# A change to a kernel

A Trainium2 kernel in raw Bass. Each change is traced through the code before it is run; then its result is given, and at the end why.

## The inputs

The reference program's inputs, by name, type and shape:

~~~text
x: float32 [32, 64, 512]
ctx_4096: float32 [32, 64, 512]
g_xattn: float32 [1]
g_ffn: float32 [1]
L0_xattn_Wq: float32 [4096, 512]
L0_xattn_Wk: float32 [1024, 512]
L0_xattn_Wv: float32 [1024, 512]
L0_xattn_Wd: float32 [512, 4096]
L0_ffn_qweight: int32 [512, 384]
L0_ffn_weight_scale: float32 [512, 1]
L0_ffn_weight_zero_point: float32 [512, 1]
L0_ffn_bias: float32 [512]
~~~

## The kernel

This version passes the check below. Parts that the changes do not touch are left out, as marked.

~~~python
from contextlib import ExitStack
import concourse.bass as bass
from concourse import mybir
F32 = mybir.dt.float32
F16 = mybir.dt.float16
I32 = mybir.dt.int32
ALU = mybir.AluOpType
ACT = mybir.ActivationFunctionType
AX = mybir.AxisListType
P = 128
B, S, D = 32, 64, 512
HEADS, GROUPS, DK = 32, 8, 128
HPG = HEADS // GROUPS
KC = D // P
TOKENS = B * S
BT = 512
BLOCKS = TOKENS // BT
TILES = BT // P
BPB = BT // S
# ... lines 20 to 26 stand in the diff
Q_SCALE = 2.0 ** -15
K_SCALE = 2.0 ** -20
P_SCALE = 2.0 ** 10
# ... lines 30 to 35 left out
def build(nc, x, ctxT, wqT, wkT, wvT, wdT, g_x, g_f, qw, w_scale, w_zero, bias, out):
    with ExitStack() as stack:
        def sb(name, shape, dt=F32):
            return stack.enter_context(nc.sbuf_tensor(name, shape, dt))
        def bank(name):
            return stack.enter_context(nc.psum_tensor(name, [P, BT], F32))
        def sem(name):
            return stack.enter_context(nc.semaphore(name))
        xacc = sb("xacc", [P, BLOCKS * TILES, D])
        xT = sb("xT", [P, 2, KC, TOKENS], F16)
        cT = sb("cT", [P, 2, KC, TOKENS], F16)
        raw_q = sb("raw_q", [P, HPG, KC, DK])
        raw_k = sb("raw_k", [P, KC, DK])
        raw_v = sb("raw_v", [P, KC, DK])
        raw_d = sb("raw_d", [P, HPG, D])
        wq = sb("wq", [P, 2, HPG, KC, DK], F16)
        wk = sb("wk", [P, 2, KC, DK], F16)
        wv = sb("wv", [P, 2, KC, DK], F16)
        wd = sb("wd", [P, 2, HPG, D], F16)
        q = sb("q", [P, 2, BPB, HPG, S], F16)
        k = sb("k", [P, 2, BT], F16)
        v_nat = sb("v_nat", [P, TILES, 2, DK], F16)
        v_dup = sb("v_dup", [P, 2, BPB, 2, DK], F16)
        sc = sb("sc", [P, PAIRS, BPB, S])
        pr = sb("pr", [P, PAIRS, BPB, 2, S], F16)
        pT = sb("pT", [P, BPB, HPG, S], F16)
        att = sb("att", [P, 2, HPG, BT], F16)
        shared = sb("shared", [P, 4096])
        c_raw = shared[:, :].rearrange("p (s n) -> p s n", s=2)
        ff_raw = shared[:, 0:1536].bitcast(I32).rearrange("p (c n) -> p c n", c=3)
# ... lines 66 to 74 stand in the diff
        row_sum = sb("row_sum", [P, PAIRS, BPB])
        row_inv = sb("row_inv", [P, PAIRS, BPB])
        gates = sb("gates", [P, 2])
        tg = sb("tg", [P, 2])
        tgy = sb("tgy", [P, 1])
        w_max = sb("w_max", [P, 4])
        w_all = sb("w_all", [P, 4])
        w_grd = sb("w_grd", [P, 4])
        w_pow = sb("w_pow", [P, 4])
        w_inv = sb("w_inv", [P, 4])
        w_mul = sb("w_mul", [P, 4])
# ... lines 86 to 94 left out
        c_mul = sb("c_mul", [P, BLOCKS])
        bn = sb("bn", [P, TILES, 6])
        mv = sb("mv", [P, TILES, 2])
# ... lines 98 to 100 left out
        rstd = sb("rstd", [P, TILES])
        x_sum = sb("x_sum", [P, BLOCKS * TILES])
        pa = [bank("pa0"), bank("pa1")]
        py = [bank("py0"), bank("py1")]
# ... lines 105 to 114 stand in the diff
        stored = sem("stored")
        const_0 = sem("const_0")
        const_ok = sem("const_ok")
        tanh_ok = sem("tanh_ok")
        tgy_ok = sem("tgy_ok")
        w_max_ok = sem("w_max_ok")
        w_max_seen = sem("w_max_seen")
        w_red_ok = sem("w_red_ok")
        w_grd_ok = sem("w_grd_ok")
        w_pow_ok = sem("w_pow_ok")
        w_inv_ok = sem("w_inv_ok")
        w_mul_ok = sem("w_mul_ok")
# ... lines 127 to 130 left out
        wk_hi, wk_lo = sem("wk_hi"), sem("wk_lo")
        wv_hi, wv_lo = sem("wv_hi"), sem("wv_lo")
        wd_hi, wd_lo = sem("wd_hi"), sem("wd_lo")
# ... lines 134 to 139 stand in the diff
        xn_ok = sem("xn_ok")
        x_hi, x_lo = sem("x_hi"), sem("x_lo")
        xT_mm = sem("xT_mm")
# ... lines 143 to 155 left out
        pT_mm, pT_ok = sem("pT_mm"), sem("pT_ok")
        av_mm, av_hi, av_lo = sem("av_mm"), sem("av_hi"), sem("av_lo")
        y_mm, y_ok = sem("y_mm"), sem("y_ok")
# ... lines 159 to 165 stand in the diff
        def groups(eng, step):
            for tb in range(BLOCKS):
                step(0, tb, True, False)
            with eng.Fori(1, GROUPS - 1) as g:
                for tb in range(BLOCKS):
                    step(g, tb, False, False)
            for tb in range(BLOCKS):
# ... lines 173 to 178 stand in the diff
        @block.sync
        def _(sp):
            def load_x(tb):
# ... lines 182 to 194 stand in the diff
                sp.wait_ge(v_hi, m + 1)
                sp.wait_ge(v_lo, m + 1)
                for half in range(2):
# ... lines 198 to 205 stand in the diff
            load_ctx(0)
            load_x(1)
            load_ctx(1)
            load_x(2)
            load_x(3)
            duplicate_v(0, 0)
            load_ctx(2)
            def step(g, tb, first, last):
                _, tbm, m = following(g, tb)
                if first and tb == 1:
                    load_ctx(3)
                if not last and tb == 0:
                    sp.wait_ge(wq_hi, 4 * (g + 1))
                    sp.wait_ge(wq_lo, 4 * (g + 1))
                    sp.wait_ge(wk_hi, g + 1)
# ... lines 221 to 233 stand in the diff
                    sp.dma_start(ff_rows[:, BIAS_ROW, :], bias.partition_broadcast(P)).then_inc(ff_ld, 16)
                if last and tb > 1:
                    store(tb - 2)
                if not (last and tb == BLOCKS - 1):
# ... lines 238 to 244 stand in the diff
            store(BLOCKS - 1)
            sp.wait_ge(stored, 16 * BLOCKS * TILES)
        @block.gpsimd
        def _(pool):
# ... lines 249 to 251 left out
            pool.affine_select(out=ident[:, :], in_=ident[:, :], compare_op=ALU.not_equal, fill=1.0, base=0,
                               pattern=[[-1, P]], channel_multiplier=1).then_inc(const_ok, 1)
            for half in range(2):
                pool.wait_ge(const_ok, half + 1)
                rows = mask[half * S:(half + 1) * S, 0, :]
                pool.affine_select(out=rows, in_=rows, compare_op=ALU.is_ge, fill=MASKED, base=0,
                                   pattern=[[-1, S]], channel_multiplier=1).then_inc(const_ok, 1)
            def reduce_ctx(tb):
# ... lines 260 to 283 stand in the diff
                        pool.wait_ge(row_ok, 3)
                    pool.wait_ge(xn_ok, BLOCKS * TILES + t + 1)
                    pool.tensor_tensor(xacc[:, t, :], xacc[:, t, :], ff_rows[:, BIAS_ROW, :],
                                       ALU.add).then_inc(xb_ok, 1)
# ... lines 288 to 290 left out
        def _(act):
            def split_ctx(tb):
                act.wait_ge(c_ld[tb], 16)
# ... lines 294 to 306 stand in the diff
            def split_wd(g):
                wait(act, y_mm, 16 * g)
                for h in range(HPG):
                    act.activation(wd[:, HI, h, :], raw_d[:, h, :], ACT.Copy, scale=w_mul[:, 3:4]).then_inc(wd_hi, 1)
            def q_part(m, h):
                act.wait_ge(q_mm, 4 * m + h + 1)
                act.activation(q[:, HI, :, h, :], pa[h % 2][:, :].rearrange("p (b s) -> p b s", b=BPB), ACT.Copy,
                               scale=Q_SCALE).then_inc(q_hi, 1)
            def k_part(m):
                act.wait_ge(k_mm, m + 1)
                act.activation(k[:, HI, :], pa[0][:, :], ACT.Copy, scale=K_SCALE).then_inc(k_hi, 1)
            def v_part(m, par):
                act.wait_ge(v_mm, m + 1)
                wait(act, v_dup_ld[1 - par], 32 * (m + par))
                act.activation(v_nat[:, :, HI, :], pa[1][:, :].rearrange("p (t n) -> p t n", t=TILES), ACT.Copy,
# ... lines 322 to 329 stand in the diff
                at = t % (BLOCKS * TILES) * P
                act.copy(xT[:, :, :, at:at + P],
                         av[t % 2][:, :].bitcast(F16).rearrange("p (c k n) -> p c k n", c=2, k=KC)).then_inc(xT_ok, 1)
# ... lines 333 to 335 left out
            def p_part(n, p):
                act.wait_ge(norm_ok, 2 * n + p + 1)
                act.copy(pr[:, p, :, HI, :], sc[:, p, :, :]).then_inc(p_hi, 1)
            def p_transposed(n, p):
                act.wait_ge(pT_mm, 2 * n + p + 1)
                act.copy(pT[:, :, 2 * p:2 * p + 2, :],
                         pp[:, :].bitcast(F16).rearrange("p (b e s) -> p b e s", b=BPB, e=2)).then_inc(pT_ok, 1)
            def av_part(n, j):
                act.wait_ge(av_mm, 4 * n + j + 1)
                for bb in range(2):
                    at = (2 * j + bb) * S
                    last = act.activation(att[:, HI, :, at:at + S],
# ... lines 348 to 360 stand in the diff
                        split_wq(g, h)
# ... lines 362 to 387 stand in the diff
                ahead = not (last and tb == BLOCKS - 1)
                reweigh = tb == 2 and not last
                ln = (tb + 2) * TILES if first and tb < 2 else (BLOCKS + tb - 1) * TILES if last and tb > 0 else None
                if ahead:
                    q_part(m, 0)
                exp(n, 0)
                if tb == 0:
                    if not first:
                        act.wait_ge(wd_ld, 16 * (g + 1))
                    split_wd(g)
                if ahead:
# ... lines 399 to 409 stand in the diff
                if ahead:
# ... lines 411 to 434 stand in the diff
                dve.wait_ge(red_ok, count)
                dve.tensor_scalar(guarded[:, cols], raw[:, cols], 1e-30, None, ALU.max).then_inc(grd_ok, 1)
                dve.wait_ge(grd_ok, count)
                dve.tensor_scalar(pow2[:, cols].bitcast(I32), guarded[:, cols].bitcast(I32), EXPONENT, None,
                                  ALU.bitwise_and).then_inc(pow_ok, 1)
                dve.wait_ge(pow_ok, count)
                dve.reciprocal(inverse[:, cols], pow2[:, cols]).then_inc(inv_ok_, 1)
                dve.wait_ge(inv_ok_, count)
                dve.tensor_scalar(factor[:, cols], inverse[:, cols], W_SCALE, None, ALU.mult).then_inc(mul_ok, 1)
            def ctx_max(tb):
# ... lines 445 to 464 stand in the diff
                                         raw_d[:, :, :].rearrange("p h n -> p (h n)"))):
                    if i not in which:
                        continue
                    if i == 3:
# ... lines 469 to 481 stand in the diff
                    dve.tensor_copy(w_now[:, :], w_prod[:, :]).then_inc(w_now_ok, 1)
                    dve.wait_ge(w_now_ok, g + 1)
                dve.tensor_scalar(f_score[:, cols], c_pow[:, cols], w_now[:, 0:1], SCORE_UNSCALE,
                                  ALU.mult, ALU.mult).then_inc(f_ok, 1)
                wait(dve, y_ok, 16 * g)
                dve.tensor_scalar(f_y[:, cols], c_pow[:, cols], w_now[:, 1:2], tgy[:, 0:1],
                                  ALU.mult, ALU.mult).then_inc(f_ok, 1)
                dve.wait_ge(f_ok, count)
            def lo_part(out, in0, scale, hi, done):
                dve.scalar_tensor_tensor(out=out, in0=in0, scalar=scale, in1=hi,
                                         op0=ALU.mult, op1=ALU.subtract).then_inc(done, 1)
            def split_wq(g, h):
                dve.wait_ge(wq_hi, 4 * g + h + 1)
                lo_part(wq[:, LO, h, :, :], raw_q[:, h, :, :], w_mul[:, 0:1], wq[:, HI, h, :, :], wq_lo)
# ... lines 496 to 505 left out
            def q_part(m, h):
                dve.wait_ge(q_hi, 4 * m + h + 1)
                lo_part(q[:, LO, :, h, :], pa[h % 2][:, :].rearrange("p (b s) -> p b s", b=BPB), Q_SCALE,
                        q[:, HI, :, h, :], q_lo)
# ... lines 510 to 516 left out
            def scores(n, tb, p):
                dve.wait_ge(s_mm, 2 * n + p + 1)
                dve.scalar_tensor_tensor(out=sc[:, p, :, :], in0=ps[:, :].rearrange("p (b s) -> p b s", b=BPB),
                                         scalar=f_score[:, tb:tb + 1], in1=mask[:, :, :].to_broadcast([P, BPB, S]),
                                         op0=ALU.mult, op1=ALU.add).then_inc(s_masked, 1)
# ... lines 522 to 524 left out
                dve.tensor_tensor(sc[:, p, :, :], sc[:, p, :, :],
                                  row_max[:, p, :].unsqueeze(2).to_broadcast([P, BPB, S]),
                                  ALU.subtract).then_inc(shifted, 1)
            def normalise(n, p):
                dve.wait_ge(exp_ok, 2 * n + p + 1)
                dve.tensor_reduce(row_sum[:, p, :], sc[:, p, :, :], AX.X, ALU.add).then_inc(sum_ok, 1)
# ... lines 531 to 533 left out
                dve.scalar_tensor_tensor(out=sc[:, p, :, :], in0=sc[:, p, :, :], scalar=P_SCALE,
                                         in1=row_inv[:, p, :].unsqueeze(2).to_broadcast([P, BPB, S]),
                                         op0=ALU.mult, op1=ALU.mult).then_inc(norm_ok, 1)
            def p_part(n, p):
                dve.wait_ge(p_hi, 2 * n + p + 1)
                dve.tensor_tensor(pr[:, p, :, LO, :], sc[:, p, :, :], pr[:, p, :, HI, :],
                                  ALU.subtract).then_inc(p_lo, 1)
            def av_part(n, j):
                dve.wait_ge(av_hi, 4 * n + j + 1)
                for bb in range(2):
                    at = (2 * j + bb) * S
                    last = dve.scalar_tensor_tensor(
                        out=att[:, LO, :, at:at + S],
                        in0=av[j % 2][:, bb * 256:(bb + 1) * 256].rearrange("p (h s) -> p h s", h=HPG),
                        scalar=AV_SCALE, in1=att[:, HI, :, at:at + S], op0=ALU.mult, op1=ALU.subtract)
                last.then_inc(av_lo, 1)
            def y_part(n, tb, j):
                dve.wait_ge(y_mm, 4 * n + j + 1)
# ... lines 552 to 565 stand in the diff
                dve.wait_ge(mv_ok, TILES * (call + 1))
                count = 13 * call
                def chained(ins):
                    nonlocal count
                    count += 1
                    ins.then_inc(rs_ok, 1)
                    dve.wait_ge(rs_ok, count)
                chained(dve.tensor_scalar(var_e[:, :], mv[:, :, 1], LN_EPS, None, ALU.add))
                chained(dve.tensor_scalar(rs[:, 4, :].bitcast(I32), var_e[:, :].bitcast(I32), 1, None,
                                          ALU.logical_shift_right))
                chained(dve.tensor_scalar(rs[:, 0, :].bitcast(I32), rs[:, 4, :].bitcast(I32), -1.0, float(RSQRT_MAGIC),
                                          ALU.mult, ALU.add))
                for i in range(3):
                    y = rs[:, i, :]
                    chained(dve.tensor_tensor(rs_t[:, 0, :], y, y, ALU.mult))
                    chained(dve.scalar_tensor_tensor(out=rs_t[:, 1, :], in0=rs_t[:, 0, :], scalar=-0.5, in1=var_e[:, :],
                                                     op0=ALU.mult, op1=ALU.mult))
# ... lines 583 to 596 stand in the diff
                for j, (word, shift) in enumerate(((0, 0), (0, 6), (1, 0), (2, 0))):
                    dve.tensor_scalar(xn[:, j % 2, :].bitcast(I32), ff_raw[:, word, :], shift, 63,
                                      ALU.logical_shift_right, ALU.bitwise_and).then_inc(ffw_int, 1)
                    dve.wait_ge(ffw_int, j + 1)
                    dve.tensor_copy(ff_w[:, j, :], xn[:, j % 2, :].bitcast(I32)).then_inc(ffw_ok, 1)
                dve.tensor_scalar(ff_rows[:, ZERO_ROW, :], ff_rows[:, ZERO_ROW, :], -1.0, None,
                                  ALU.mult).then_inc(row_ok, 1)
                dve.tensor_scalar(ff_rows[:, SCALE_ROW, :], ff_rows[:, SCALE_ROW, :], tg[:, 1:2], 1.0 / XN_SCALE,
# ... lines 605 to 644 stand in the diff
                ahead = not (last and tb == BLOCKS - 1)
                reweigh = tb == 2 and not last
                ln = (tb + 2) * TILES if first and tb < 2 else (BLOCKS + tb - 1) * TILES if last and tb > 0 else None
                if first:
                    if tb == 0:
                        dve.wait_ge(const_ok, 3)
                    unscale(g, slice(tb, tb + 1), 2 * (tb + 1))
                elif tb == 0:
                    unscale(g, slice(0, BLOCKS), 2 * BLOCKS + 2 * g)
                scores(n, tb, 0)
                if ahead:
                    q_part(m, 0)
                scores(n, tb, 1)
# ... lines 658 to 700 stand in the diff
                            split_wq(g + 1, 2 * j)
                            split_wq(g + 1, 2 * j + 1)
# ... lines 703 to 716 stand in the diff
            def product(out, stationary, moving, count):
                for i in range(count):
                    for a, b in PASSES:
                        last = pe.matmul(out, stationary(a, i), moving(b, i),
                                         start=(i == 0 and (a, b) == PASSES[0]),
                                         stop=(i == count - 1 and (a, b) == PASSES[-1]))
                return last
            def q_unit(gm, tbm, m, h, in_first):
                pe.wait_ge(wq_hi, 4 * gm + h + 1)
                pe.wait_ge(wq_lo, 4 * gm + h + 1)
                if h == 0:
                    if in_first:
                        pe.wait_ge(xT_ok, TILES * (tbm + 1))
                    wait(pe, k_hi, m)
                    wait(pe, k_lo, m)
                elif h == 1:
                    wait(pe, v_hi, m)
                    wait(pe, v_lo, m)
# ... lines 735 to 737 left out
                product(pa[h % 2][:, :], lambda a, i: wq[:, a, h, i, :], lambda b, i: xT[:, b, i, toks(tbm)],
                        KC).then_inc(q_mm, 1)
            def k_unit(gm, tbm, m, in_first):
                pe.wait_ge(wk_hi, gm + 1)
# ... lines 742 to 748 stand in the diff
                        KC).then_inc(k_mm, 1)
            def v_unit(gm, tbm, m, tiles):
# ... lines 751 to 755 left out
                for t in tiles:
                    at = tbm * BT + t * P
                    last = product(pa[1][:, t * P:(t + 1) * P], lambda a, i: cT[:, a, i, at:at + P],
                                   lambda b, i: wv[:, b, i, :], KC)
                if TILES - 1 in tiles:
                    last.then_inc(v_mm, 1)
            def score_unit(n, p):
# ... lines 763 to 767 left out
                wait(pe, s_masked, 2 * n + p)
# ... lines 769 to 775 left out
            def p_transpose(n, p):
                pe.wait_ge(p_hi, 2 * n + p + 1)
                pe.wait_ge(p_lo, 2 * n + p + 1)
                wait(pe, pT_ok, 2 * n + p)
# ... lines 780 to 784 left out
            def av_unit(n, par, j):
# ... lines 786 to 788 left out
                wait(pe, av_hi, 4 * n + j - 1)
                wait(pe, av_lo, 4 * n + j - 1)
# ... lines 791 to 797 left out
            def y_unit(g, n, j):
# ... lines 799 to 803 left out
                wait(pe, y_ok, 4 * n + j - 1)
                product(py[j % 2][:, :], lambda a, h: att[:, a, h, j * P:(j + 1) * P],
                        lambda b, h: wd[:, b, h, :], HPG).then_inc(y_mm, 1)
            def ln_transpose(t, av_before):
                pe.wait_ge(x_hi, t + 1)
                pe.wait_ge(x_lo, t + 1)
                wait(pe, xT_ok, t - 1)
                wait(pe, av_hi, av_before)
                wait(pe, av_lo, av_before)
                bank16 = av[t % 2][:, :].bitcast(F16)
# ... lines 814 to 822 stand in the diff
            def ffn_unit(t, y_before):
                if t == 0:
                    pe.wait_ge(ffw_ok, 4)
                pe.wait_ge(xT_ok, BLOCKS * TILES + t + 1)
                if t % TILES < 2:
                    pe.wait_ge(y_ok, y_before)
                wait(pe, f_zero, t - 1)
                for i in range(KC):
                    for a in (HI, LO):
                        last = pe.matmul(py[t % 2][:, :], xT[:, a, i, t * P:(t + 1) * P], ff_w[:, i, :],
                                         start=(i == 0 and a == HI), stop=(i == KC - 1 and a == LO))
# ... lines 834 to 845 left out
            def step(g, tb, first, last):
                n = 4 * g + tb
                gm, tbm, m = following(g, tb)
                ahead = not (last and tb == BLOCKS - 1)
                in_first = first and tbm > 0
                ln = (tb + 2) * TILES if first and tb < 2 else (BLOCKS + tb - 1) * TILES if last and tb > 0 else None
# ... lines 852 to 878 left out
                if ffn:
                    pe.wait_ge(f_zero, (tb - 1) * TILES)
# ... lines 881 to 927 left out
~~~

## The check

Each version is built for the chip and then run in the instruction-level simulator with its race detector on. The run must end, and the outputs must be finite and agree with the reference within bounds. A version can fail by a data race, a semaphore race, a deadlock, NaN or inf, wrong values, a read of memory that it has not written, or a refusal by the build. The simulator fills memory that was never written with NaN and refuses most reads of bytes that still belong to an earlier tile. The race detector takes semaphore waits and drains, with what follows from them, as order. Queue order serves between TensorE's matmuls and transposes, except in the row-tile case below; on another engine it does not order a compute instruction's write after an earlier compute instruction's read, whatever the distance. It also counts as data races, when nothing orders them, two engines on one PSUM bank and 32-partition quadrant, reads included; two matmuls from different row tiles of one tiling mode into one bank and quadrant; and two Pool instructions in which different Q7 cores both read or both write the same 16 partitions, the cores being counted from each operand's start partition. A wait on an engine's compute instruction covers its earlier compute instructions. Most reads of SBUF or PSUM bytes last written under another tensor's name are refused, padding included.

## Change 1, to the kernel above

~~~diff
--- before.py
+++ after.py
@@ -20,7 +20,8 @@
 PAIRS = HPG // 2
 HI, LO = 0, 1
 PASSES = ((HI, HI), (HI, LO), (LO, HI))
-UNITS = 10
+SLOTS = 3
+FFN_POOL_TILES = 2 * TILES
 LN_EPS = 1e-5
 XN_SCALE = 2.0 ** 8
 W_SCALE = 2.0 ** 12
@@ -66,9 +67,9 @@
         ff_w = shared[:, 1536:2560].bitcast(F16).rearrange("p (j n) -> p j n", j=4)
         ff_rows = shared[:, 2560:4096].rearrange("p (r n) -> p r n", r=3)
         ZERO_ROW, SCALE_ROW, BIAS_ROW = range(3)
-        xn = sb("xn", [P, 2, D])
-        xs = sb("xs", [P, 2, D])
-        xh = sb("xh", [P, 2, 2, D], F16)
+        xn = sb("xn", [P, SLOTS, D])
+        xh = sb("xh", [P, SLOTS, 2, D], F16)
+        xs = [raw_k[:, :, :].rearrange("p k n -> p (k n)"), raw_v[:, :, :].rearrange("p k n -> p (k n)")]
         ident = sb("ident", [P, P], F16)
         mask = sb("mask", [P, 1, S])
         row_max = sb("row_max", [P, PAIRS, BPB])
@@ -105,10 +106,12 @@
         av = [bank("av0"), bank("av1")]
         ps = bank("ps")
         pp = bank("pp")
+        x0_ld = [sem(f"x0_ld{i}") for i in range(TILES)]
         x_ld = [sem(f"x_ld{i}") for i in range(BLOCKS)]
         c_ld = [sem(f"c_ld{i}") for i in range(BLOCKS)]
         g_ld = sem("g_ld")
-        wqkv_ld = sem("wqkv_ld")
+        wq_ld = sem("wq_ld")
+        wkv_ld = sem("wkv_ld")
         wd_ld = sem("wd_ld")
         ff_ld = sem("ff_ld")
         v_dup_ld = [sem("v_dup_ld0"), sem("v_dup_ld1")]
@@ -134,6 +137,7 @@
         c_max_ok, c_red_ok, c_grd_ok, c_pow_ok, c_inv_ok, c_mul_ok = [
             sem(s) for s in ("c_max_ok", "c_red_ok", "c_grd_ok", "c_pow_ok", "c_inv_ok", "c_mul_ok")]
         c_hi, c_lo = sem("c_hi"), sem("c_lo")
+        c_scaled = sem("c_scaled")
         bn_ok = sem("bn_ok")
         mv_ok = sem("mv_ok")
         rs_ok = sem("rs_ok")
@@ -159,7 +163,8 @@
         ffw_int, ffw_ok = sem("ffw_int"), sem("ffw_ok")
         row_ok = sem("row_ok")
         f_mm = sem("f_mm")
-        f_zero, f_scaled, xb_ok, f_out = sem("f_zero"), sem("f_scaled"), sem("xb_ok"), sem("f_out")
+        f_zero, f_scaled, xb_ok = sem("f_zero"), sem("f_scaled"), sem("xb_ok")
+        out_pool, out_dve = sem("out_pool"), sem("out_dve")
         def wait(eng, s, count):
             if not isinstance(count, int) or count > 0:
                 eng.wait_ge(s, count)
@@ -173,6 +178,8 @@
                 step(GROUPS - 1, tb, False, True)
         def following(g, tb):
             return (g, tb + 1, 4 * g + tb + 1) if tb + 1 < BLOCKS else (g + 1, 0, 4 * g + BLOCKS)
+        def scales(g):
+            return g + 2
         def toks(tb):
             return slice(tb * BT, (tb + 1) * BT)
         block = stack.enter_context(nc.Block())
@@ -182,13 +189,14 @@
                 sp.dma_start(xacc[:, tb * TILES:(tb + 1) * TILES, :],
                              x[tb * TILES:(tb + 1) * TILES].rearrange("t p d -> p t d")).then_inc(x_ld[tb], 16)
             def load_ctx(tb):
-                wait(sp, c_hi, tb - 1)
-                wait(sp, c_lo, tb - 1)
+                wait(sp, c_scaled, tb - 1)
+                wait(sp, c_lo, 4 * (tb - 1))
                 sp.dma_start(c_raw[:, tb % 2, :], ctxT[tb]).then_inc(c_ld[tb], 16)
-            def load_qkv(g):
-                sp.dma_start(raw_k[:, :, :], wkT[g].rearrange("p (k n) -> p k n", k=KC)).then_inc(wqkv_ld, 16)
-                sp.dma_start(raw_q[:, :, :, :], wqT[g].rearrange("p (h k n) -> p h k n", h=HPG, k=KC)).then_inc(wqkv_ld, 16)
-                sp.dma_start(raw_v[:, :, :], wvT[g].rearrange("p (k n) -> p k n", k=KC)).then_inc(wqkv_ld, 16)
+            def load_q(g):
+                sp.dma_start(raw_q[:, :, :, :], wqT[g].rearrange("p (h k n) -> p h k n", h=HPG, k=KC)).then_inc(wq_ld, 16)
+            def load_kv(g):
+                sp.dma_start(raw_k[:, :, :], wkT[g].rearrange("p (k n) -> p k n", k=KC)).then_inc(wkv_ld, 16)
+                sp.dma_start(raw_v[:, :, :], wvT[g].rearrange("p (k n) -> p k n", k=KC)).then_inc(wkv_ld, 16)
             def load_d(g):
                 sp.dma_start(raw_d[:, :, :], wdT[g].rearrange("p (h n) -> p h n", h=HPG)).then_inc(wd_ld, 16)
             def duplicate_v(m, par):
@@ -198,8 +206,10 @@
                     for src in range(2):
                         sp.dma_start(v_dup[half * S:(half + 1) * S, par, src::2, :, :],
                                      v_nat[src * S:(src + 1) * S, :, :, :]).then_inc(v_dup_ld[par], 16)
-            load_x(0)
-            load_qkv(0)
+            load_q(0)
+            for t in range(TILES):
+                sp.dma_start(xacc[:, t, :], x[t]).then_inc(x0_ld[t], 16)
+            load_kv(0)
             load_d(0)
             sp.dma_start(gates[:, 0:1], g_x.partition_broadcast(P)).then_inc(g_ld, 16)
             sp.dma_start(gates[:, 1:2], g_f.partition_broadcast(P)).then_inc(g_ld, 16)
@@ -221,13 +231,14 @@
                     sp.wait_ge(wk_lo, g + 1)
                     sp.wait_ge(wv_hi, g + 1)
                     sp.wait_ge(wv_lo, g + 1)
-                    load_qkv(g + 1)
+                    load_q(g + 1)
+                    load_kv(g + 1)
                     sp.wait_ge(wd_hi, 4 * (g + 1))
                     sp.wait_ge(wd_lo, 4 * (g + 1))
                     load_d(g + 1)
                 if last and tb == 0:
-                    sp.wait_ge(c_hi, BLOCKS)
-                    sp.wait_ge(c_lo, BLOCKS)
+                    sp.wait_ge(c_scaled, BLOCKS)
+                    sp.wait_ge(c_lo, 4 * BLOCKS)
                     sp.dma_start(ff_raw, qw.rearrange("c p n -> p c n")).then_inc(ff_ld, 16)
                     sp.dma_start(ff_rows[:, ZERO_ROW, :], w_zero.partition_broadcast(P)).then_inc(ff_ld, 16)
                     sp.dma_start(ff_rows[:, SCALE_ROW, :], w_scale.partition_broadcast(P)).then_inc(ff_ld, 16)
@@ -238,7 +249,10 @@
                     duplicate_v(m, tbm % 2)
             def store(tb):
                 for t in range(tb * TILES, (tb + 1) * TILES):
-                    sp.wait_ge(f_out, t + 1)
+                    if t < FFN_POOL_TILES:
+                        sp.wait_ge(out_pool, t + 1)
+                    else:
+                        sp.wait_ge(out_dve, t - FFN_POOL_TILES + 1)
                     sp.dma_start(out[t], xacc[:, t, :]).then_inc(stored, 16)
             groups(sp, step)
             store(BLOCKS - 2)
@@ -260,24 +274,58 @@
                 pool.wait_ge(c_max_ok, tb + 1)
                 pool.partition_all_reduce(c_all[:, tb:tb + 1], c_max[:, tb:tb + 1], P,
                                           bass.bass_isa.ReduceOp.max).then_inc(c_red_ok, 1)
-            def reduce_w(g):
-                pool.wait_ge(w_max_ok, 4 * (g + 1))
+            def reduce_w(maxima, cols):
+                pool.wait_ge(w_max_ok, maxima)
                 pool.sem_inc(w_max_seen, 1)
-                pool.partition_all_reduce(w_all[:, :], w_max[:, :], P,
+                pool.partition_all_reduce(w_all[:, cols], w_max[:, cols], P,
                                           bass.bass_isa.ReduceOp.max).then_inc(w_red_ok, 1)
+            def ctx_lo(tb):
+                pool.wait_ge(c_hi, tb + 1)
+                pool.wait_ge(c_scaled, tb + 1)
+                for kc in range(KC):
+                    pool.tensor_tensor(cT[:, LO, kc, toks(tb)], c_raw[:, tb % 2, kc * BT:(kc + 1) * BT],
+                                       cT[:, HI, kc, toks(tb)], ALU.subtract).then_inc(c_lo, 1)
+            def ln_lo(t):
+                pool.wait_ge(x_hi, t + 1)
+                pool.tensor_tensor(xh[:, t % SLOTS, LO, :], xn[:, t % SLOTS, :], xh[:, t % SLOTS, HI, :],
+                                   ALU.subtract).then_inc(x_lo, 1)
             pool.wait_ge(const_ok, 3)
-            reduce_w(0)
+            reduce_w(1, slice(0, 1))
             pool.wait_ge(w_red_ok, 1)
+            for t in range(3):
+                ln_lo(t)
+            pool.wait_ge(x_lo, 3)
+            reduce_w(4, slice(1, 4))
+            pool.wait_ge(w_red_ok, 2)
+            ln_lo(3)
+            pool.wait_ge(x_lo, 4)
             reduce_ctx(0)
             pool.wait_ge(c_red_ok, 1)
+            ctx_lo(0)
+            for t in range(TILES, 2 * TILES):
+                ln_lo(t)
+            pool.wait_ge(x_lo, 2 * TILES)
             reduce_ctx(1)
             def step(g, tb, first, last):
-                if first and tb in (1, 2):
-                    reduce_ctx(tb + 1)
-                if not last and tb == (2 if first else 1):
-                    reduce_w(g + 1)
+                if first and tb < 3:
+                    if tb > 0:
+                        pool.wait_ge(x_lo, (tb + 1) * TILES)
+                        reduce_ctx(tb + 1)
+                    pool.wait_ge(c_red_ok, tb + 2)
+                    ctx_lo(tb + 1)
+                if first and tb < 2:
+                    for t in range(TILES):
+                        ln_lo((tb + 2) * TILES + t)
+                if not last and tb == 1:
+                    if first:
+                        pool.wait_ge(x_lo, BLOCKS * TILES)
+                    reduce_w(4 * (g + 2), slice(0, 4))
                 if last and tb > 0:
                     residual(tb - 1)
+                if last and tb > 1:
+                    for t in range((tb - 2) * TILES, (tb - 1) * TILES):
+                        pool.wait_ge(f_scaled, t + 1)
+                        pool.tensor_tensor(xacc[:, t, :], xacc[:, t, :], xs[t % 2], ALU.add).then_inc(out_pool, 1)
             def residual(tb):
                 for t in range(tb * TILES, (tb + 1) * TILES):
                     if t == 0:
@@ -294,13 +342,15 @@
                 act.wait_ge(c_mul_ok, tb + 1)
                 act.activation(cT[:, HI, :, toks(tb)], c_raw[:, tb % 2, :].rearrange("p (k n) -> p k n", k=KC),
                                ACT.Copy, scale=c_mul[:, tb:tb + 1]).then_inc(c_hi, 1)
+                act.activation(c_raw[:, tb % 2, :], c_raw[:, tb % 2, :], ACT.Copy,
+                               scale=c_mul[:, tb:tb + 1]).then_inc(c_scaled, 1)
             def split_wq(g, h):
                 if h == 0:
-                    act.wait_ge(w_mul_ok, g + 1)
+                    act.wait_ge(w_mul_ok, scales(g) if not isinstance(g, int) or g > 0 else 1)
                 act.activation(wq[:, HI, h, :, :], raw_q[:, h, :, :], ACT.Copy,
                                scale=w_mul[:, 0:1]).then_inc(wq_hi, 1)
             def split_wk(g):
-                act.wait_ge(w_mul_ok, g + 1)
+                act.wait_ge(w_mul_ok, scales(g))
                 act.activation(wk[:, HI, :, :], raw_k[:, :, :], ACT.Copy, scale=w_mul[:, 1:2]).then_inc(wk_hi, 1)
             def split_wv(g):
                 act.activation(wv[:, HI, :, :], raw_v[:, :, :], ACT.Copy, scale=w_mul[:, 2:3]).then_inc(wv_hi, 1)
@@ -322,8 +372,8 @@
                                scale=K_SCALE).then_inc(v_hi, 1)
             def ln_hi(t, summed):
                 act.wait_ge(xn_ok, t + 1)
-                wait(act, xT_mm, t - 1)
-                act.activation(xh[:, t % 2, HI, :], xn[:, t % 2, :], ACT.Copy,
+                wait(act, xT_mm, t - SLOTS + 1)
+                act.activation(xh[:, t % SLOTS, HI, :], xn[:, t % SLOTS, :], ACT.Copy,
                                accum_out=x_sum[:, t - BLOCKS * TILES:t - BLOCKS * TILES + 1] if summed else None).then_inc(x_hi, 1)
             def ln_out(t):
                 act.wait_ge(xT_mm, t + 1)
@@ -348,13 +398,6 @@
                                           av[j % 2][:, bb * 256:(bb + 1) * 256].rearrange("p (h s) -> p h s", h=HPG),
                                           ACT.Copy, scale=AV_SCALE)
                 last.then_inc(av_hi, 1)
-            def block_tiles(tb, base, summed):
-                t0 = base + tb * TILES
-                ln_hi(t0, summed)
-                for t in range(t0 + 1, t0 + TILES):
-                    ln_hi(t, summed)
-                    ln_out(t - 1)
-                ln_out(t0 + TILES - 1)
             def next_weights(g, part):
                 if part == 0:
                     for h in range(HPG):
@@ -362,26 +405,34 @@
                 else:
                     split_wk(g)
                     split_wv(g)
-            block_tiles(0, 0, False)
+            def flow(t0, summed, i):
+                kind, t = ((ln_hi, 0), (ln_hi, 1), (ln_hi, 2), (ln_out, 0), (ln_hi, 3), (ln_out, 1), (ln_out, 2),
+                           (ln_out, 3))[i]
+                if kind is ln_hi:
+                    ln_hi(t0 + t, summed)
+                else:
+                    ln_out(t0 + t)
+            next_weights(0, 0)
+            for i in range(8):
+                flow(0, False, i)
             act.wait_ge(g_ld, 32)
             act.activation(tg[:, :], gates[:, :], ACT.Tanh).then_inc(tanh_ok, 1)
-            next_weights(0, 0)
             next_weights(0, 1)
             split_ctx(0)
             q_part(0, 0)
             q_part(0, 1)
-            ln_hi(TILES, False)
+            flow(TILES, False, 0)
+            flow(TILES, False, 1)
             q_part(0, 2)
-            ln_hi(TILES + 1, False)
-            ln_out(TILES)
+            flow(TILES, False, 2)
+            flow(TILES, False, 3)
             q_part(0, 3)
-            ln_hi(TILES + 2, False)
-            ln_out(TILES + 1)
+            flow(TILES, False, 4)
+            flow(TILES, False, 5)
             k_part(0)
-            ln_hi(TILES + 3, False)
-            ln_out(TILES + 2)
+            flow(TILES, False, 6)
             v_part(0, 0)
-            ln_out(TILES + 3)
+            flow(TILES, False, 7)
             def step(g, tb, first, last):
                 n = 4 * g + tb
                 gm, tbm, m = following(g, tb)
@@ -399,11 +450,11 @@
                     q_part(m, 1)
                 p_part(n, 0)
                 exp(n, 1)
+                if first and tb < 3:
+                    split_ctx(tb + 1)
                 if ahead:
                     q_part(m, 2)
                 p_part(n, 1)
-                if first and tb < 3:
-                    split_ctx(tb + 1)
                 if ahead:
                     q_part(m, 3)
                 p_transposed(n, 0)
@@ -411,24 +462,27 @@
                     k_part(m)
                 p_transposed(n, 1)
                 av_part(n, 0)
+                if ln is not None:
+                    flow(ln, last, 0)
                 av_part(n, 1)
+                if ln is not None:
+                    flow(ln, last, 1)
                 if ahead:
                     v_part(m, tbm % 2)
+                if ln is not None:
+                    flow(ln, last, 2)
                 av_part(n, 2)
                 if reweigh:
                     next_weights(g + 1, 0)
-                if ln is not None:
-                    ln_hi(ln, last)
                 av_part(n, 3)
                 if reweigh:
                     next_weights(g + 1, 1)
                 if ln is not None:
-                    for t in range(ln + 1, ln + TILES):
-                        ln_hi(t, last)
-                        ln_out(t - 1)
-                    ln_out(ln + TILES - 1)
+                    for i in range(3, 8):
+                        flow(ln, last, i)
             groups(act, step)
-            block_tiles(BLOCKS - 1, BLOCKS * TILES, True)
+            for i in range(8):
+                flow((2 * BLOCKS - 1) * TILES, True, i)
         @block.vector
         def _(dve):
             def power_of_two(raw, guarded, pow2, inverse, factor, cols, red_ok, grd_ok, pow_ok, inv_ok_, mul_ok, count):
@@ -445,20 +499,14 @@
                 dve.wait_ge(c_ld[tb], 16)
                 dve.tensor_reduce(c_max[:, tb:tb + 1], c_raw[:, tb % 2, :], AX.X, ALU.max,
                                   apply_absolute_value=True).then_inc(c_max_ok, 1)
-            def ctx_lo(tb):
+            def ctx_scale(tb):
                 power_of_two(c_all, c_grd, c_pow, c_inv, c_mul, slice(tb, tb + 1),
                              c_red_ok, c_grd_ok, c_pow_ok, c_inv_ok, c_mul_ok, tb + 1)
-                dve.wait_ge(c_mul_ok, tb + 1)
-                dve.wait_ge(c_hi, tb + 1)
-                for kc in range(KC):
-                    last = dve.scalar_tensor_tensor(out=cT[:, LO, kc, toks(tb)],
-                                                    in0=c_raw[:, tb % 2, kc * BT:(kc + 1) * BT],
-                                                    scalar=c_mul[:, tb:tb + 1], in1=cT[:, HI, kc, toks(tb)],
-                                                    op0=ALU.mult, op1=ALU.subtract)
-                last.then_inc(c_lo, 1)
             def weight_max(g, which):
                 if 0 in which:
-                    dve.wait_ge(wqkv_ld, 48 * (g + 1))
+                    dve.wait_ge(wq_ld, 16 * (g + 1))
+                if 1 in which:
+                    dve.wait_ge(wkv_ld, 32 * (g + 1))
                 for i, raw in enumerate((raw_q[:, :, :, :].rearrange("p h k n -> p (h k n)"),
                                          raw_k[:, :, :].rearrange("p k n -> p (k n)"),
                                          raw_v[:, :, :].rearrange("p k n -> p (k n)"),
@@ -469,13 +517,14 @@
                         dve.wait_ge(wd_ld, 16 * (g + 1))
                     dve.tensor_reduce(w_max[:, i:i + 1], raw, AX.X, ALU.max,
                                       apply_absolute_value=True).then_inc(w_max_ok, 1)
-            def weight_scale(g):
-                power_of_two(w_all, w_grd, w_pow, w_inv, w_mul, slice(0, 4),
-                             w_red_ok, w_grd_ok, w_pow_ok, w_inv_ok, w_mul_ok, g + 1)
+            def weight_scale(g, cols, count):
+                power_of_two(w_all, w_grd, w_pow, w_inv, w_mul, cols,
+                             w_red_ok, w_grd_ok, w_pow_ok, w_inv_ok, w_mul_ok, count)
+            def weight_products(g, count):
                 for i in range(2):
                     dve.tensor_tensor(w_prod[:, i:i + 1], w_pow[:, 2 * i:2 * i + 1], w_pow[:, 2 * i + 1:2 * i + 2],
                                       ALU.mult).then_inc(w_prod_ok, 1)
-                dve.wait_ge(w_mul_ok, g + 1)
+                dve.wait_ge(w_mul_ok, count)
             def unscale(g, cols, count):
                 if cols.start == 0:
                     dve.wait_ge(w_prod_ok, 2 * (g + 1))
@@ -552,14 +601,16 @@
                 t = tb * TILES + j
                 dve.scalar_tensor_tensor(out=xacc[:, t, :], in0=py[j % 2][:, :], scalar=f_y[:, tb:tb + 1],
                                          in1=xacc[:, t, :], op0=ALU.mult, op1=ALU.add).then_inc(y_ok, 1)
+            def ln_bn(tb, t, second):
+                if second:
+                    dve.wait_ge(y_ok, 4 * (BLOCKS * (GROUPS - 1) + tb) + t + 1)
+                elif tb == 0:
+                    dve.wait_ge(x0_ld[t], 16)
+                else:
+                    dve.wait_ge(x_ld[tb], 16)
+                dve.bn_stats(bn[:, t, :], xacc[:, tb * TILES + t, :]).then_inc(bn_ok, 1)
             def ln_stats(tb, second):
                 call = tb + (BLOCKS if second else 0)
-                if second:
-                    dve.wait_ge(y_ok, 4 * (BLOCKS * (GROUPS - 1) + tb + 1))
-                else:
-                    dve.wait_ge(x_ld[tb], 16)
-                for t in range(TILES):
-                    dve.bn_stats(bn[:, t, :], xacc[:, tb * TILES + t, :]).then_inc(bn_ok, 1)
                 for t in range(TILES):
                     dve.wait_ge(bn_ok, TILES * call + t + 1)
                     dve.bn_aggr(mv[:, t, :], bn[:, t, :]).then_inc(mv_ok, 1)
@@ -583,14 +634,15 @@
                     chained(dve.scalar_tensor_tensor(out=rs[:, i + 1, :], in0=rs_t[:, 1, :], scalar=1.5, in1=y,
                                                      op0=ALU.add, op1=ALU.mult))
                 chained(dve.tensor_scalar(rstd[:, :], rs[:, 3, :], XN_SCALE, None, ALU.mult))
-            def ln_tile(t):
-                wait(dve, x_hi, t - 1)
+            def ln_norm(t):
+                wait(dve, x_lo, t - SLOTS + 1)
                 at = t % TILES
-                dve.tensor_scalar(xn[:, t % 2, :], xacc[:, t % (BLOCKS * TILES), :], mv[:, at, 0:1], rstd[:, at:at + 1],
-                                  ALU.subtract, ALU.mult).then_inc(xn_ok, 1)
+                dve.tensor_scalar(xn[:, t % SLOTS, :], xacc[:, t % (BLOCKS * TILES), :], mv[:, at, 0:1],
+                                  rstd[:, at:at + 1], ALU.subtract, ALU.mult).then_inc(xn_ok, 1)
+            def ln_lo(t):
+                dve.wait_ge(x_hi, t + 1)
                 dve.wait_ge(xn_ok, t + 1)
-                dve.wait_ge(x_hi, t + 1)
-                dve.tensor_tensor(xh[:, t % 2, LO, :], xn[:, t % 2, :], xh[:, t % 2, HI, :],
+                dve.tensor_tensor(xh[:, t % SLOTS, LO, :], xn[:, t % SLOTS, :], xh[:, t % SLOTS, HI, :],
                                   ALU.subtract).then_inc(x_lo, 1)
             def ffn_weights():
                 dve.wait_ge(ff_ld, 64)
@@ -605,40 +657,56 @@
                                   ALU.mult, ALU.mult).then_inc(row_ok, 1)
                 dve.tensor_scalar(ff_rows[:, BIAS_ROW, :], ff_rows[:, BIAS_ROW, :], tg[:, 1:2], None,
                                   ALU.mult).then_inc(row_ok, 1)
-            def ffn_out(t):
+            def ffn_scaled(t):
+                wait(dve, out_pool, min(t - 1, FFN_POOL_TILES))
                 dve.wait_ge(f_mm, t + 1)
-                dve.scalar_tensor_tensor(out=xs[:, t % 2, :], in0=ff_rows[:, ZERO_ROW, :],
-                                         scalar=x_sum[:, t:t + 1],
+                dve.scalar_tensor_tensor(out=xs[t % 2], in0=ff_rows[:, ZERO_ROW, :], scalar=x_sum[:, t:t + 1],
                                          in1=py[t % 2][:, :], op0=ALU.mult, op1=ALU.add).then_inc(f_zero, 1)
                 dve.wait_ge(f_zero, t + 1)
-                dve.tensor_tensor(xs[:, t % 2, :], xs[:, t % 2, :], ff_rows[:, SCALE_ROW, :],
-                                  ALU.mult).then_inc(f_scaled, 1)
+                dve.tensor_tensor(xs[t % 2], xs[t % 2], ff_rows[:, SCALE_ROW, :], ALU.mult).then_inc(f_scaled, 1)
+            def ffn_out(t):
+                ffn_scaled(t)
                 dve.wait_ge(f_scaled, t + 1)
                 dve.wait_ge(xb_ok, t + 1)
-                dve.tensor_tensor(xacc[:, t, :], xacc[:, t, :], xs[:, t % 2, :], ALU.add).then_inc(f_out, 1)
+                dve.tensor_tensor(xacc[:, t, :], xacc[:, t, :], xs[t % 2], ALU.add).then_inc(out_dve, 1)
+            weight_max(0, (0,))
+            ln_bn(0, 0, False)
+            ln_bn(0, 1, False)
+            weight_scale(0, slice(0, 1), 1)
+            ln_bn(0, 2, False)
+            ln_bn(0, 3, False)
             ln_stats(0, False)
+            for t in range(SLOTS):
+                ln_norm(t)
+            weight_max(0, (1, 2))
+            ln_norm(SLOTS)
+            split_wq(0, 0)
+            weight_max(0, (3,))
+            ctx_max(0)
+            split_wq(0, 1)
+            weight_scale(0, slice(1, 4), 2)
+            weight_products(0, 2)
+            split_wq(0, 2)
+            split_wq(0, 3)
+            ctx_scale(0)
             for t in range(TILES):
-                ln_tile(t)
-            weight_max(0, range(4))
-            ctx_max(0)
-            weight_scale(0)
-            for h in range(HPG):
-                split_wq(0, h)
+                ln_bn(1, t, False)
             split_wk(0)
             split_wv(0)
-            ctx_lo(0)
+            q_part(0, 0)
+            ln_stats(1, False)
+            q_part(0, 1)
+            for t in range(SLOTS):
+                ln_norm(TILES + t)
+            q_part(0, 2)
             dve.wait_ge(tanh_ok, 1)
             dve.tensor_scalar(tgy[:, :], tg[:, 0:1], Y_UNSCALE, None, ALU.mult).then_inc(tgy_ok, 1)
             dve.wait_ge(tgy_ok, 1)
-            q_part(0, 0)
-            ln_stats(1, False)
-            for h in range(1, HPG):
-                q_part(0, h)
-                ln_tile(TILES + h - 1)
+            q_part(0, 3)
+            ln_norm(TILES + SLOTS)
+            ctx_max(1)
             k_part(0)
-            ln_tile(2 * TILES - 1)
             v_part(0)
-            ctx_max(1)
             def step(g, tb, first, last):
                 n = 4 * g + tb
                 gm, tbm, m = following(g, tb)
@@ -658,43 +726,54 @@
                 normalise(n, 0)
                 if ahead:
                     q_part(m, 1)
+                if first and tb < 3:
+                    ctx_scale(tb + 1)
                 p_part(n, 0)
-                if first and tb in (1, 2):
-                    ctx_max(tb + 1)
                 normalise(n, 1)
                 if ahead:
                     q_part(m, 2)
                 p_part(n, 1)
-                if first and tb < 3:
-                    ctx_lo(tb + 1)
-                if reweigh and not first:
-                    weight_scale(g + 1)
+                if reweigh:
+                    weight_scale(g + 1, slice(0, 4), scales(g + 1))
+                    weight_products(g + 1, scales(g + 1))
                 if last and tb > 1:
+                    for t in range((tb - 2) * TILES, (tb - 1) * TILES):
+                        ffn_scaled(t)
+                if ln is not None:
                     for t in range(TILES):
-                        ffn_out((tb - 2) * TILES + t)
+                        ln_bn(ln // TILES % BLOCKS, t, last)
                 if ahead:
                     q_part(m, 3)
                 if tb == 0:
                     split_wd(g)
                 if ahead:
                     k_part(m)
-                if reweigh and first:
-                    weight_max(g + 1, range(4))
                 if ln is not None:
                     ln_stats(ln // TILES % BLOCKS, last)
+                    for t in range(SLOTS):
+                        ln_norm(ln + t)
+                low = ln is not None and last
                 av_part(n, 0)
+                if low:
+                    ln_lo(ln)
                 av_part(n, 1)
+                if low:
+                    ln_lo(ln + 1)
                 if ahead:
                     v_part(m)
-                if reweigh and first:
-                    weight_scale(g + 1)
+                if low:
+                    ln_lo(ln + 2)
                 for j in range(TILES):
-                    if ln is not None:
-                        ln_tile(ln + j)
                     y_part(n, tb, j)
+                    if last and tb == BLOCKS - 1:
+                        ln_bn(tb, j, True)
                     if j < 2:
                         av_part(n, j + 2)
-                    if tb == 1 and not first and not last:
+                    if ln is not None and j == 0:
+                        ln_norm(ln + SLOTS)
+                    if low and j == 1:
+                        ln_lo(ln + 3)
+                    if tb == 1 and not last:
                         weight_max(g + 1, ((0,), (1, 2), (3,), ())[j])
                     if reweigh:
                         if j < 2:
@@ -703,14 +782,21 @@
                         elif j == 2:
                             split_wk(g + 1)
                             split_wv(g + 1)
+                    if first and tb < 2 and j == 2:
+                        ctx_max(tb + 2)
                 if last and tb == 0:
                     ffn_weights()
             groups(dve, step)
             ln_stats(BLOCKS - 1, True)
-            for t in range((BLOCKS - 1) * TILES, BLOCKS * TILES):
-                ln_tile(BLOCKS * TILES + t)
+            t0 = (BLOCKS - 1) * TILES
+            for t in range(SLOTS):
+                ln_norm(BLOCKS * TILES + t0 + t)
+            for t in range(t0, t0 + TILES):
+                ln_lo(BLOCKS * TILES + t)
+                if t == t0:
+                    ln_norm(BLOCKS * TILES + t0 + SLOTS)
                 ffn_out(t - TILES)
-            for t in range((BLOCKS - 1) * TILES, BLOCKS * TILES):
+            for t in range(t0, t0 + TILES):
                 ffn_out(t)
         @block.tensor
         def _(pe):
@@ -742,7 +828,7 @@
                 pe.wait_ge(wk_lo, gm + 1)
                 if in_first:
                     pe.wait_ge(c_hi, tbm + 1)
-                    pe.wait_ge(c_lo, tbm + 1)
+                    pe.wait_ge(c_lo, 4 * (tbm + 1))
                 pe.wait_ge(q_hi, 4 * m + 3)
                 pe.wait_ge(q_lo, 4 * m + 3)
                 product(pa[0][:, :], lambda a, i: wk[:, a, i, :], lambda b, i: cT[:, b, i, toks(tbm)],
@@ -814,9 +900,9 @@
                 for c in (HI, LO):
                     for i in range(KC):
                         if t < BLOCKS * TILES:
-                            part = xh[:, t % 2, c, i * P:(i + 1) * P]
+                            part = xh[:, t % SLOTS, c, i * P:(i + 1) * P]
                         else:
-                            part = xh[:, t % 2, c, :].rearrange("p (i j) -> p j i", j=KC)[:, i, :]
+                            part = xh[:, t % SLOTS, c, :].rearrange("p (i j) -> p j i", j=KC)[:, i, :]
                         at = (c * KC + i) * P
                         last = pe.transpose(bank16[:, at:at + P], part, ident[:, :])
                 last.then_inc(xT_mm, 1)
~~~

### Trace

1. The hunks in order:
   - Constants: `UNITS` goes; `SLOTS = 3` and `FFN_POOL_TILES = 8` come.
   - Buffers: `xn` and `xh` get three slots; `xs` becomes views of `raw_k` and `raw_v`.
   - Semaphores: `x0_ld[4]`, `wq_ld`, `wkv_ld`, `c_scaled`, `out_pool` and `out_dve` are new; `wqkv_ld` and `f_out` go.
   - `scales(g) = g + 2`.
   - SP: loads are split; `load_ctx` waits on `c_scaled` and four `c_lo` per block; stores wait on two output semaphores.
   - Pool: takes `ctx_lo`, the first-pass `ln_lo`, a split `reduce_w`, and the final add for tiles 0 to 7.
   - ACT: `split_ctx` gains an in-place scaling of `c_raw`; LN work is re-interleaved through `flow`.
   - DVE: `ln_bn`, `ln_norm`, `ln_lo`, `ffn_scaled` and `ffn_out` are split and moved; weight scaling is in two parts.
   - PE: `c_lo` count is times 4; `xh` is indexed modulo `SLOTS`.

2. Split weight scaling, group 0. DVE `weight_max(0, (0,))` gives `w_max_ok` 1. Pool `reduce_w(1, slice(0, 1))` gives `w_red_ok` 1. `weight_scale(0, slice(0, 1), 1)` ends with `w_mul_ok` 1. Then `(1, 2)` and `(3,)` bring `w_max_ok` to 4, the reduction of columns 1 to 3 brings `w_red_ok` to 2, and count 2 follows. Group 1 needs `4 * (0 + 2) = 8` maxima and `scales(1) = 3`; group 7 needs 32 and 9. The numbers agree. ACT's `split_wq(0, 0)` waits for 1 and reads only column 0; `split_wk(0)` waits for 2.

3. Loads. The two `wkv_ld` DMAs are waited at `32 * (g + 1)`, the full sum for both. `wq_ld` is waited at 16 per group. Each first-block x tile has its own `x0_ld[t]`, waited at 16. A partial count cannot pass for a whole DMA here; the Trainium skill on DMA completion says that only the full increment means landed data. This closes.

4. First-pass LN slots. `ln_norm(3)` writes slot 0 and waits `x_lo` >= 1, which is Pool's `ln_lo(0)` reading that slot. Pool's read itself waited `x_hi` >= 1, so ACT's read is also done. `ln_hi(3)` waits `xT_mm` >= 1 before rewriting `xh` slot 0, after the transposes of tile 0. `xn_ok` 4 follows `x_lo` 1, so Pool's read of `xh` HI is ordered too. For t=15, slot 0, the waits are `x_lo` 13 and `xT_mm` 13, the previous user being tile 12. These hold.

5. New context path on ACT. The lines are:
   - `act.wait_ge(c_mul_ok, tb + 1)`
   - `act.activation(cT[:, HI, :, toks(tb)], c_raw[:, tb % 2, :]..., scale=...).then_inc(c_hi, 1)`
   - `act.activation(c_raw[:, tb % 2, :], c_raw[:, tb % 2, :], ACT.Copy, ...).then_inc(c_scaled, 1)`

   The first activation reads all 2048 columns of the slot; the second writes all of them. For tb=0 this is slot 0, bytes 0 to 8191 per partition of `shared`. Does anything order that write after the first activation's read? The first raises `c_hi` to 1, but ACT has no `wait_ge(c_hi, 1)` between the two; the hunk prints them consecutively. Under the check, queue order on ACT does not order a write after an earlier read. Pool's `wait_ge(c_hi, ...)` does not hold ACT. The pair is therefore unordered, for tb=0 and again for tb=1, 2 and 3.

6. Other parties to `c_raw`. DVE's `ctx_max(0)` read precedes ACT's write through `c_max_ok`, `c_red_ok` and `c_mul_ok`. Pool's `ctx_lo` waits on both `c_hi` and `c_scaled`. `load_ctx(2)` waits `c_scaled` 1 and `c_lo` 4, which cover the first slot's users. Only the ACT read against the ACT write stays open. The older passing code had no such pair: ACT read `c_raw` and never wrote it.

7. `xs` over `raw_k` and `raw_v`. Is group 7's weight data still in use? `ffn_scaled(0)` waits `f_mm` 1; that PE work comes after the first `k_unit` and `v_unit` of group 7, and the k path waits `wk_lo` 8. SP issues no `load_kv` in the last group. `ffn_scaled` writes under the same tensor names before Pool reads. No stale read appears.

8. Final adds, last group, tb=2. Before this step `xn_ok` stands at 20: sixteen first-pass tiles and tiles 16 to 19 from tb=1. DVE runs `ffn_scaled(0)` to `ffn_scaled(3)` before `ln_stats` and `ln_norm(20)`. `ffn_scaled(2)` has `wait(dve, out_pool, min(1, 8))`, so it needs `out_pool` >= 1. What does Pool do in the same step? It calls `residual(1)` first, whose t=4 waits `xn_ok` >= 16 + 4 + 1 = 21. Only afterwards come `wait_ge(f_scaled, 1)` and the add that increments `out_pool`. DVE waits for Pool's first output; Pool waits for DVE's `ln_norm(20)`, queued behind that DVE wait. At tb=1 Pool runs only `residual(0)`, so no earlier `out_pool` increment exists. This is a cycle on every schedule, but it sits in the last of eight groups.

9. PE and SP counts. `k_unit` waits `c_lo` at `4 * (tbm + 1)`, matching four increments per block. Stores split at t=8: `out_pool` up to 8, `out_dve` 1 to 8. These counts agree, although the cycle of step 8 prevents the stores.

10. Weighing. Two faults are certain: the unordered in-place write of `c_raw` in `split_ctx(0)`, in the prologue, and the Pool and DVE cycle in the last group's tb=2. The first is reached long before the second. With the race detector on, the forecast is a data race on `c_raw` between two neighbouring ACT instructions; the deadlock would remain behind it.

Verdict before the run: it fails with a data race (chance of passing: 3 in 100).

### Result

The version deadlocked.

~~~text
DeadlockException: Deadlock detected!
simulate(): machine quiescent with 54 timeline(s) still parked — deadlock:
  core 0 I-1069: parked on SemWait { wait: SyncWait { sync_type: semaphore, id: 180, ant_name: Some("av_mm"), wait_mode: sem_ge_imm, wait_value: Some(121), wait_reg: None }, receive_overhead_ns: 8 }
  core 0 I-199: parked on SemWait { wait: SyncWait { sync_type: semaphore, id: 192, ant_name: Some("out_pool"), wait_mode: sem_ge_imm, wait_value: Some(1), wait_reg: None }, receive_overhead_ns: 0 }
  core 0 I-2420: parked on SemWait { wait: SyncWait { sync_type: semaphore, id: 192, ant_name: Some("out_pool"), wait_mode: sem_ge_imm, wait_value: Some(1), wait_reg: None }, receive_overhead_ns: 11 }
  core 0 I-363: parked on SemWait { wait: SyncWait { sync_type: semaphore, id: 154, ant_name: Some("xn_ok"), wait_mode: sem_ge_imm, wait_value: Some(21), wait_reg: None }, receive_overhead_ns: 35 }
[cut]
~~~

## Trying a fix

Step 8: Pool is parked on xn_ok 21; DVE and SP's store on out_pool 1; av_mm 121 starves downstream. Pool's adds must precede residual(tb - 1). They also lack an own-queue wait on xb_ok, as does step 5's c_raw write on c_hi; both are supplied.

~~~diff
--- before.py
+++ after.py
@@ -321,10 +321,11 @@
                         pool.wait_ge(x_lo, BLOCKS * TILES)
                     reduce_w(4 * (g + 2), slice(0, 4))
-                if last and tb > 0:
-                    residual(tb - 1)
                 if last and tb > 1:
+                    pool.wait_ge(xb_ok, (tb - 1) * TILES)
                     for t in range((tb - 2) * TILES, (tb - 1) * TILES):
                         pool.wait_ge(f_scaled, t + 1)
                         pool.tensor_tensor(xacc[:, t, :], xacc[:, t, :], xs[t % 2], ALU.add).then_inc(out_pool, 1)
+                if last and tb > 0:
+                    residual(tb - 1)
             def residual(tb):
                 for t in range(tb * TILES, (tb + 1) * TILES):
@@ -343,4 +344,5 @@
                 act.activation(cT[:, HI, :, toks(tb)], c_raw[:, tb % 2, :].rearrange("p (k n) -> p k n", k=KC),
                                ACT.Copy, scale=c_mul[:, tb:tb + 1]).then_inc(c_hi, 1)
+                act.wait_ge(c_hi, tb + 1)
                 act.activation(c_raw[:, tb % 2, :], c_raw[:, tb % 2, :], ACT.Copy,
                                scale=c_mul[:, tb:tb + 1]).then_inc(c_scaled, 1)
~~~

At tb=2 the adds need only residual(0), finished at tb=1, and f_scaled 1 to 4, so out_pool rises before residual(1) needs xn_ok 21; tb=3 repeats this for tiles 4 to 7. The xb_ok thresholds are 4 and 8, and c_hi reaches tb + 1 just before its wait, so neither can block. The remaining risk is a fault in the tail, which the first run never reached, or in PE lines that are left out. Chance of passing: 80 in 100.

The patched version passed the check.

The run confirms that the cycle is gone and no race was reported; the patched version was not run on a chip. It cures the deadlock. "Pool's adds must precede" is too wide: DVE needs the first two of each four before the residual. `residual(tb - 1)` may now start later, and in `split_ctx` ACT waits for its first activation to complete before it starts the second. No run tested the `c_hi` wait alone.

## Why change 1 failed

Each queue stops at an unmet wait, as the printed code has it, so when each of two queues waits for an increment that stands behind the other's wait, neither increment comes. Before the change DVE did the final add itself. Its `ffn_out` for the tiles of block `tb - 2` needed `xb_ok` from the residual of the step before, and no wait of DVE's in front of the `ln_tile` work that the current residual needs was for a Pool instruction queued behind that residual. A chip would hang as well.

The trace in hindsight. Step 8 reached the reported deadlock, and its numbers recount correctly. Step 10 ranked it second, behind the unordered pair of step 5, which it called a certain fault, and forecast a data race; the run reported the deadlock. The stated queue rule supports the suspicion. The first run reported no race on `c_raw`, and the patched version adds the `c_hi` wait.

Step 10 treated a rule applied to one pair as being as firm as a wait cycle that can be counted on every schedule. The printed waits alone proved the cycle.

No step examined the failing version's Pool add on `xacc[:, t, :]` after `residual` wrote the same tile, with no `xb_ok` wait. The patched version adds that wait. Whether its absence would be reported is not shown by a run.

To carry over. When a final stage moves to another engine, list both queues in program order for each step that uses it, and check that the increment one engine awaits does not stand behind a wait for that engine's own later work. A cycle counted this way deserves at least the weight of a suspected race on a neighbouring pair.
